# A change to a kernel

A Trainium2 kernel in raw Bass. Each change is traced through the code before it is run; then its result is given, and at the end why.

## The inputs

From the reference program:

~~~python
kernel_name = 'mk_gps_d1_gnn_r8_34b063'
~~~

The reference program's inputs, by name, type and shape:

~~~text
x: float32 [6250, 256]
src: int32 [206250]
dst: int32 [206250]
L0_gnn_W: float32 [256, 256]
L0_gnn_b: float32 [256]
L0_mix_w_qkv: float32 [1536, 256]
L0_mix_w_out: float32 [256, 512]
L0_mix_b_out: float32 [256]
L0_ffn_gate_w: float32 [256, 8]
L0_ffn_gate_b: float32 [8]
L0_ffn_w1: float32 [8, 256, 1024]
L0_ffn_b1: float32 [8, 1024]
L0_ffn_w2: float32 [8, 1024, 256]
L0_ffn_b2: float32 [8, 256]
~~~

## The kernel

This version passes the check below. Parts that the changes do not touch are left out, as marked.

~~~python
import concourse.bass as bass
import numpy as np
from concourse import mybir
from collections import namedtuple
from contextlib import ExitStack
F32 = mybir.dt.float32
F32R = mybir.dt.float32r
F16 = mybir.dt.float16
BF16 = mybir.dt.bfloat16
I32 = mybir.dt.int32
ALU = mybir.AluOpType
ACT = mybir.ActivationFunctionType
# ... lines 13 to 15 left out
D = 256
DC = D // P
E = 206250
NB = -(-N // P)
# ... lines 20 to 36 left out
assert ROW * NROW == E and SC * SP_ == NROW and EP >= TAIL > 0
# ... lines 38 to 43 left out
SLOTS = TILES // GROUP
# ... lines 45 to 50 left out
NE = 8
FF = 1024
FC = FF // P
CAP = -(-5 * N // (4 * NE))
CT = -(-CAP // P)
CROWS = CT * P
CLAST = CAP - (CT - 1) * P
CEVEN = -(-CAP // 2) * 2
HSCALE = 2048.0
TOKW = 2 * D
# ... lines 61 to 74 stand in the diff
ROW_PAIR = 3
assert 0 < NB % ROW_PAIR and 2 + NB // ROW_PAIR < KV_C
assert NB % EB == 0
KSTEP = 256.0
MIX_STEPS = 6
FIN_STEPS = MIX_STEPS + 1
GROUP_STEPS = 17
ROUTES = ((0, 8), (8, 15), (15, 21), (21, 23))
assert all(a[1] == b[0] for a, b in zip(ROUTES, ROUTES[1:])) and ROUTES[-1][1] == NQ - 1
ROUTE_W = 2 * max(b - a for a, b in ROUTES)
TINY = 1e-30
DG = D + NE
GROUPS = ((0, CT // 2), (CT // 2, CT // 4), (CT // 2 + CT // 4, CT - CT // 2 - CT // 4))
UPS = len(GROUPS) * FC
Y_STEPS = 2
NY = 4
NH = 4
XB = 6
GATHERED = (7, 13, 19)
# ... lines 94 to 107 stand in the diff
ROWS_LATE = {1: 2, 2: 3}
def finish_starts():
    starts = []
    for q in range(NQ - 1):
        ready = 0 if q in GATHERED else (AT_POS[2 * q + 1] + 2) * SLOTS
        starts.append(max([ready] + [s + GSPACE for s in starts[-1:]]))
    assert all(s % CG == 0 for s in starts) and all(starts[q] - starts[q - 1] == GSPACE for q in GATHERED)
    assert starts[NQ - 2] + 2 * SLOTS == len(DENSE) * SLOTS
    return starts
def build(nc, x, src, dst, gnn_w, gnn_b, w_qkv, w_out, b_out, gate_w, gate_b, w1, b1, w2, b2, out):
# ... lines 118 to 120 left out
    def sem(name):
        return ctx.enter_context(nc.semaphore(name))
# ... lines 123 to 133 left out
    reg_c = room(early, "reg_c", [P, 8832])
# ... lines 135 to 143 left out
    reg_d = sb("reg_d", [P, 3328])
    xn_all = reg_a[:, 0:NB * D].rearrange("p (t d) -> p t d", t=NB)
# ... lines 146 to 155 left out
    assert o <= NB * D
    WN = DC * FF
    h_all = reg_b[:, :].bitcast(F16).rearrange("p (l t d) -> p l t d", l=2, t=NB)
# ... lines 159 to 170 left out
    assert g + 1024 + D <= NB * D
# ... lines 172 to 175 left out
    src_raw = reg_c[:, 0:NT].bitcast(I32)
    lo16, hi16 = (reg_c[:, k * NT:(k + 1) * NT].bitcast(F16).rearrange("p (t w) -> p t w", w=2) for k in range(2))
    o = 2 * NT
    hi_i, lo_i = (reg_c[:, o + k * NT:o + (k + 1) * NT].bitcast(I32) for k in range(2))
    assert 2 * NT <= HBUF * (LOW + HIGH) * HT // 2
    oh_lo, oh_hi = [], []
    for _ in range(HBUF):
        oh_lo.append(reg_c[:, o:o + LOW * HT // 2].bitcast(F16).rearrange("p (t v) -> p t v", t=HT))
        o += LOW * HT // 2
        oh_hi.append(reg_c[:, o:o + HIGH * HT // 2].bitcast(F16).rearrange("p (t v) -> p t v", t=HT))
        o += HIGH * HT // 2
    next_row, next_col, fold = reg_c[:, o:o + P], reg_c[:, o + P:o + 2 * P], reg_c[:, o + 2 * P:o + 2 * P + LOW]
    o += 3 * P
    assert o <= 8832
# ... lines 190 to 196 stand in the diff
    o += 2 * SLOT
    x_keys = reg_c[:, o:o + SLOT].bitcast(F16).rearrange("p (w j) -> p w j", w=2)
    o += SLOT
    kT_all = [reg_c[:, o + 2 * k * SLOT:o + 2 * (k + 1) * SLOT].bitcast(F16).rearrange("p (w t u) -> p w t u", w=2, u=2)
              for k in range(3)]
    kT, x_kT = kT_all[0:2], kT_all[2]
    o += 6 * SLOT
    x_src, x_lo = (reg_c[:, o + j * SLOT:o + (j + 1) * SLOT].bitcast(I32) for j in range(2))
    o += 2 * SLOT
    key_i = reg_c[:, o:o + 2 * SLOT].bitcast(I32).rearrange("p (w j) -> p w j", w=2)
    o += 2 * SLOT
    def route_room(n):
        nonlocal o
        o += n
        return reg_c[:, o - n:o]
# ... lines 212 to 220 left out
    assert o <= 8832
# ... lines 222 to 226 left out
    b_out_at, b_out_hl = reg_d[:, o:o + P // 2].bitcast(F16), reg_d[:, o + P // 2:o + P // 2 + D // 2].bitcast(F16)
    assert o + P // 2 + D // 2 <= 3328
# ... lines 229 to 279 left out
    deg_rs = sb("deg_rs", [P, NB])
# ... lines 281 to 299 left out
    assert o <= 2048
    o = 2048
    over_rows = [over_room(2 * OVER * D).rearrange("p (m c d) -> p m c d", m=2, c=OVER) for _ in range(2)]
    assert o <= 4096
    over_sb = [rows[:, :, 0, :] for rows in over_rows]
# ... lines 305 to 366 left out
    head_set, head_cnt, row_set, rows_in = (
        sem("head_set"), sem("head_cnt"), sem("row_set"), sem("rows_in"))
    rows_ok, sums_set = sem("rows_ok"), sem("sums_set")
    edge_set, end_ready, degin_set, degT_ready, more_set, more_out = (
        sem(n) for n in ("edge_set", "end_ready", "degin_set", "degT_ready", "more_set", "more_out"))
    slots_in, key_int = sem("slots_in"), sem("key_int")
    hi_set, hist_out, deg_ready = sem("hi_set"), sem("hist_out"), sem("deg_ready")
    wT_ready, wT_out = sem("wT_ready"), sem("wT_out")
    hot_ready, hot_used, hist_done = sem("hot_ready"), sem("hot_used"), sem("hist_done")
    deg_rt, deg_ok = sem("deg_rt"), sem("deg_ok")
# ... lines 377 to 383 stand in the diff
    key_set, key_ready, key_out, tiles_set, tile_ready, tile_out = (
        sem(n) for n in ("key_set", "key_ready", "key_out", "tiles_set", "tile_ready", "tile_out"))
    agg_done, agg_out = sem("agg_done"), sem("agg_out")
    h_stored, idx_set, acc_out = sem("h_stored"), sem("idx_set"), sem("acc_out")
    x_done = sem("x_done")
    either = [sem(f"round_or_gather{n}") for n in range(9)]
    x_pool, x_in_s, x_dve, x_key, x_keyT, x_keyT_out, x_tiles, x_tile, x_tile_out = either
    acc_in = [[either[m * GACC + k] for k in range(GACC)] for m in range(2)]
    over_src_in, over_row_in, over_pe, over_set, sparse_dve = either[4:9]
    kvT_ready, kvT_out, xnT_st = sem("kvT_ready"), sem("kvT_out"), sem("xnT_st")
    kv_ready, kv_sq, k_out, kv_dve, kv_root, v_out, dots_done = (
        sem(n) for n in ("kv_ready", "kv_sq", "k_out", "kv_dve", "kv_root", "v_out", "dots_done"))
# ... lines 396 to 402 left out
    x_ld, xT_ld, slots_clear = sem("x_ld"), sem("xT_ld"), sem("slots_clear")
    fin_dve, fin_scaled = sem("fin_dve"), sem("fin_scaled")
    fin_mix, fin_relu, fin_ss, fin_nr, fin_var, fin_sd2, fin_xn2, fin_xn2T, fin_xn2T_out, fin_xn2_hi, fin_xn2_lo = (
        sem(n) for n in ("fin_mix", "fin_relu", "fin_ss", "fin_nr", "fin_var", "fin_sd2", "fin_xn2",
                         "fin_xn2T", "fin_xn2T_out", "fin_xn2_hi", "fin_xn2_lo"))
    fin_gate, tok_st, out_st = sem("fin_gate"), sem("tok_st"), sem("out_st")
    route_d, route_exp, route_hot, route_cum, slot_hot, slot_used, inv_added = (
        sem(n) for n in ("route_d", "route_exp", "route_hot", "route_cum", "slot_hot", "slot_used", "inv_added"))
# ... lines 411 to 418 left out
        sem(n) for n in ("xT_ready", "xT_hi_set", "xT_lo_set", "up_ready", "hid_full_set", "hid_hi_set", "hid_lo_set"))
    down_ready, y_read, y_scaled, y_dve, y_fixed, y_ready = (
        sem(n) for n in ("down_ready", "y_read", "y_scaled", "y_dve", "y_fixed", "y_ready"))
# ... lines 422 to 438 left out
    last_fin = Finish(
        one(D), halves(place_of(D)), one(D), one(D), one(D), one(TOKW), halves(reg_c[:, 0:D]),
        halves(reg_c[:, D:2 * D]), [place_of(D)], *(place_of(1) for _ in range(6)), [place_of(6)], one(2),
        bank[3][:, 0:D].rearrange("p (m d) -> p m d", m=1), halves(bank[5][:, 0:D]))
    rooms = iter(range(2 * D, LON))
    def of_three(n):
        at = [next(rooms) for _ in range(3 * n)]
        part = reg_c[:, at[0]:at[-1] + 1]
        return part.rearrange("p (m d) -> p m d", m=3) if n > 1 else part
    last_hot = of_three(NE // 2).rearrange("p m d -> p (m d)").bitcast(F16).rearrange("p (m e) -> p m e", m=3)
    last_route = Route(
        *(of_three(NE) for _ in range(5)), last_hot, *(of_three(1) for _ in range(8)),
        *(of_three(1).bitcast(I32) for _ in range(3)),
        *(reg_c[:, LON + k * P:LON + (k + n) * P].rearrange("p (m d) -> p m d", m=3) for k, n in ((0, 3),)),
        reg_c[:, LON + 3 * P:LON + 3 * P + 3 * NE * CT].rearrange("p (m d) -> p m d", m=3),
        reg_c[:, LON + 5 * P:LON + 8 * P].rearrange("p (m d) -> p m d", m=3),
# ... lines 455 to 473 left out
        at = p * SLOTS + s
        return [(q, at - starts[q]) for q in range(NQ - 1) if 0 <= at - starts[q] < 2 * SLOTS]
    def main_phase(eng, gnn, prepare, first, second, tail, sparse, group, ahead=None):
# ... lines 477 to 479 left out
        def pairs(with_rounds):
# ... lines 481 to 487 left out
            for i, (q0, q1) in enumerate(ROUTES[:-1]):
                with eng.Fori(max(q0, 1), q1) as q:
                    pair(q)
                group(i)
# ... lines 492 to 506 left out
    def kv_phase(eng, early_steps, pair, late_pair):
        early_steps()
        pair(0)
        with eng.Fori(0, KV_C // 2 - 1) as i:
            pair(i * 2 + 1, 1)
            pair(i * 2 + 2, 0)
        pair(KV_C - 1, 1)
        for i in range(KV_C, NQ + 1):
            late_pair(i, i % 2)
    def finish_slot(first, second, p, s):
        for q, at in active(p, s):
# ... lines 518 to 527 left out
    def head_cols(h):
        return slice(h * INNER, (h + 1) * INNER)
# ... lines 530 to 543 left out
    def h_tiles(q, half):
        first = sum(len(t) for p, t in H_LATE.items() if p < q)
        cut = H_TILES if q == NQ else len(H_LATE[q]) // 2
        return [(first + j, t) for j, t in enumerate(H_LATE[q]) if (j >= cut) == half]
# ... lines 548 to 569 left out
    def columns(g):
        t0, n = GROUPS[g]
        return slice(t0 * P, min((t0 + n) * P, CEVEN))
# ... lines 573 to 579 left out
    def _(sp):
# ... lines 581 to 590 left out
        for g, (t, n) in enumerate(XG):
# ... lines 592 to 594 left out
            sp.dma_start(xn_all[:, t:t + n, :],
                         x[t * P:(t + n) * P, :].rearrange("(t p) d -> p t d", p=P)).then_inc(x_in[g], 16)
        sp.dma_start(xn_all[0:LAST, NB - 1, :], x[(NB - 1) * P:N, :]).then_inc(x_in[3], 16)
# ... lines 598 to 608 left out
        def pair_rows(rows, q):
            first, n = q * (2 * P), 2 * P
            if blocks_of(q) == 1:
                n = LAST if rows is x or rows is out else P
            rows = rows[ds(first, n), :]
            return rows if blocks_of(q) == 1 else rows.rearrange("(m p) d -> p m d", m=2)
# ... lines 615 to 679 left out
    def _(pool):
        g = nc.gpsimd
        g.memset(src_raw[:, TAIL:NT], NPAD - 1).then_inc(pads_set, 1)
        g.memset(xn_all[:, NB - 1, :], 0.0).then_inc(pads_set, 1)
# ... lines 684 to 696 left out
        for half in range(2):
            at = slice(half * DH, (half + 1) * DH)
# ... lines 699 to 735 left out
        g.tensor_scalar(less16[:, :], ident[:, :], -1.0 / HSCALE, None, ALU.mult).then_inc(consts, 1)
# ... lines 737 to 740 left out
        def chain(ins):
            n_edge[0] += 1
            ins.then_inc(edge_pool, 1)
            pool.wait_ge(edge_pool, n_edge[0])
# ... lines 745 to 761 left out
        def starts_of(b0):
            at = slice(b0, b0 + EB)
            pool.wait_ge(sums_set, b0 + EB)
            chain(g.tensor_scalar(row_less[:, at], row_less[:, at], 0.5, None, ALU.mult))
            chain(g.tensor_tensor(edge_0[:, at], row_e[:, at], row_less[:, at], ALU.add))
# ... lines 767 to 774 left out
        chain(g.tensor_scalar(row_e[:, :], row_f[:, :], float(ROW), ROW / 2, ALU.mult, ALU.add))
# ... lines 776 to 784 left out
        def more(b, rounds):
            def work(r):
# ... lines 787 to 789 left out
                g.tensor_copy(x_at[:, :], at).then_inc(x_pool, 1)
                pool.wait_ge(x_pool, r * 3 + 1)
                apart(pool)
                g.tensor_scalar(x_next[:, :], x_at[:, :], float(SLOT), float(E), ALU.add, ALU.min).then_inc(x_pool, 1)
                pool.wait_ge(x_pool, r * 3 + 2)
                apart(pool)
                g.tensor_copy(at, x_next[:, :])
                g.tensor_copy(x_idx[:, :], x_next[:, :]).then_inc(x_pool, 1)
                pool.wait_ge(x_pool, r * 3 + 3)
                apart(pool)
                g.indirect_dma_start(out=x_src[:, :], out_offset=None, in_=src_table,
# ... lines 801 to 820 stand in the diff
            if with_rounds and not fixed(b, 0):
                more(b - 1, rounds_of(pool, b - 1))
        n_scattered = [0]
        def scatter_next():
            b = n_scattered[0]
            n_scattered[0] += 1
            i = next(i for i, (q0, q1) in enumerate(ROUTES) if b < 2 * q1)
            if b == 2 * ROUTES[i][0]:
                pool.wait_ge(slot_hot, i + 1)
            if b == 0:
                pool.wait_ge(slots_clear, 16)
# ... lines 832 to 836 left out
                                 in_=token[:, b, :], in_offset=None, bounds_check=NE * CROWS - 1, oob_is_err=False
                                 ).then_inc(placed, 16)
        def group(i):
            pool.wait_ge(slot_hot, i + 1)
            if i == 0:
                pool.wait_ge(slots_clear, 16)
            for b in range(2 * ROUTES[i][0], 2 * ROUTES[i][1]):
                scatter(b)
        def tail():
            more(NB - 1, rounds_of(pool, NB - 1))
# ... lines 847 to 864 stand in the diff
                pool.wait_ge(over_set, 3)
                for n in range(GB * OVER):
                    g.indirect_dma_start(out=over_src[:, n:n + 1], out_offset=None, in_=src_table,
                                         in_offset=bass.IndirectOffsetOnAxis(ap=over_edge[:, n:n + 1], axis=0)
                                         ).then_inc(over_src_in, 16)
            def over_fetch(i):
                pool.wait_ge(over_set, 4)
                if i:
                    pool.wait_ge(over_row_in, 16 * 2 * OVER * i)
                for m in range(2):
# ... lines 875 to 879 left out
            for i, q in enumerate(GATHERED):
# ... lines 881 to 883 left out
                for j in range(GROUNDS):
                    for m in range(2):
                        n = (i * GROUNDS + j) * 2 + m
                        if n == OVER_AT:
                            over_edges()
                        if (j, m) == (OVER_ROWS_AT, 0):
                            over_fetch(i)
                        if n % SCATTER_EACH == 0 and n_scattered[0] < min(
                                routed_at(GATHER_AT + GATHER_STEP * n), 2 * ROUTES[0][1]):
# ... lines 893 to 904 left out
            p = int(GATHER_AT + GATHER_STEP * len(GATHERED) * GROUNDS * 2)
# ... lines 906 to 911 left out
        main_phase(pool, gnn, lambda b, s: None, lambda q, s: None, lambda q, s: None, tail, sparse, group)
# ... lines 913 to 924 left out
        def low_w1(e):
            pool.wait_ge(w1_hi_set, e + 1)
            apart(pool)
            g.tensor_tensor(w1_lo[:, :, :], w1_raw, w1_hi[:, :, :].bitcast(F32), ALU.subtract).then_inc(w1_lo_set, 1)
# ... lines 929 to 932 left out
        def expert(e, k, more):
# ... lines 934 to 954 left out
            for group, (t0, n) in enumerate(GROUPS):
# ... lines 956 to 961 left out
                def add_rows():
                    for c in range(t0, t0 + n):
# ... lines 964 to 967 left out
                        if after and c > t0:
                            take(k, c - 1, gx_in[k][(c - 1) * 2 // CT])
                        store(c)
                    if after:
                        take(k, t0 + n - 1, gx_in[k][(t0 + n - 1) * 2 // CT])
                def empty_rows():
                    for c in range(t0, t0 + n):
# ... lines 975 to 977 left out
                def store_rows():
                    for c in range(t0, t0 + n):
                        store(c)
                    if group:
                        for c in range(t0, t0 + n):
                            pool.wait_ge(y_st[c % NY], 16 * NE * CT // NY)
                if more:
                    if_filled(pool, count, group, add_rows, ((y_ready, e * CT + t0, n),), empty_rows)
                else:
                    if_filled(pool, count, group, store_rows, ())
# ... lines 988 to 990 left out
    def _(act):
# ... lines 992 to 1011 left out
        def node_rows(t):
            return xn_all[:, ds(t, 1), :].rearrange("p a d -> p (a d)")
# ... lines 1014 to 1036 left out
        def high_T(q, k):
# ... lines 1038 to 1040 left out
            a.activation(turned[k][:, 0, 0:w, :], kvT_ps[:, 0:w * D].rearrange("p (m d) -> p m d", m=w), ACT.Copy,
                         scale=HSCALE).then_inc(kvT_out, 1)
        def low_T(q, k):
            w = blocks_of(q)
            act.wait_ge(kvT_ready, q * 2 + 2)
            a.activation(turned[k][:, 1, 0:w, :], kvT_ps[:, 0:w * D].rearrange("p (m d) -> p m d", m=w), ACT.Copy,
                         scale=HSCALE).then_inc(xnT_set, 1)
        def kv_squares(q, m):
            act.wait_ge(kv_ready, 2 if fixed(q, 0) and m == 0 else q * 4 + 2 * m + 1)
            a.activation(sq[:, m, 0:H, 0:DH], kv_ps[m][0][:, :].rearrange("p (h d) -> p h d", d=DH), ACT.Square,
                         scale=HSCALE ** -2)
            act.wait_ge(kv_ready, q * 4 + 2 * m + 2)
            a.activation(sq[:, m, H:2 * H, 0:DH], kv_ps[m][1][:, :].rearrange("p (h d) -> p h d", d=DH), ACT.Square,
                         scale=HSCALE ** -2).then_inc(kv_sq, 1)
        def kv_copies(q, m):
            a.activation(k_sb[:, m, :], kv_ps[m][0][:, :], ACT.Copy, scale=HSCALE ** -2).then_inc(k_out, 1)
            act.wait_ge(hw_ready, q * 2 + m + 1)
            apart(act)
            a.activation(node_rows(q * 2 + m), hw_ps, ACT.Copy).then_inc(hw_out, 1)
        def kv_roots(q, m):
            act.wait_ge(kv_dve, q * 2 + m + 1)
            at = slice(m * 2 * H, (m + 1) * 2 * H)
# ... lines 1063 to 1077 left out
        def kv_pair(q, k, rows=0):
# ... lines 1079 to 1086 left out
            if rows:
                row_sums((q - 1) * ROW_PAIR, rows)
            if fixed(q, NQ - 1):
                h_high(q, 0)
            if nxt is not None:
# ... lines 1092 to 1097 left out
                if fixed(q, KV_C):
# ... lines 1099 to 1102 left out
        def roots():
            act.wait_ge(deg_set, 1)
            a.activation(deg_sd[:, :], deg[:, :], ACT.Sqrt, scale=HSCALE ** 2).then_inc(deg_rt, 1)
            act.wait_ge(degin_set, 2)
            a.activation(in_sd[:, :], rin[:, :], ACT.Sqrt, scale=HSCALE ** 2).then_inc(deg_rt, 1)
        def h_high(q, half):
            for _, t in h_tiles(q, half):
                act.wait_ge(hw_out, t + 1)
                a.activation(h_all[:, 0, t, :], xn_all[:, t, :], ACT.Copy, scale=deg_rs[:, t:t + 1]).then_inc(h_hi, 1)
        def late_pair(q, k):
            kv_pair(q, k)
            if q == KV_C:
                act.wait_ge(deg_ok, 1)
# ... lines 1116 to 1119 left out
        def early_steps():
# ... lines 1121 to 1135 left out
            for h in range(2):
                act.wait_ge(unit_set, h + 1)
                a.activation(wkv_hl[:, 0, :, head_cols(h)], wkv_f[:, :, head_cols(h)], ACT.Copy, scale=HSCALE
# ... lines 1139 to 1144 left out
            a.activation(gw_hl[:, 0], gw_f, ACT.Copy, scale=HSCALE).then_inc(unit_hi, 1)
# ... lines 1146 to 1149 left out
        early_steps()
        kv_pair(0, 0)
        full = NB // ROW_PAIR
        with act.Fori(0, full // 2) as i:
            kv_pair(i * 2 + 1, 1, ROW_PAIR)
            kv_pair(i * 2 + 2, 0, ROW_PAIR)
        kv_pair(full + 1, 1, NB % ROW_PAIR)
        with act.Fori(full // 2 + 1, KV_C // 2) as i:
            for k in range(2):
                kv_pair(i * 2 + k, k)
# ... lines 1160 to 1166 stand in the diff
        def more(b, k, rounds):
            def work(r):
                act.wait_ge(x_keyT, r + 1)
                apart(act)
                a.activation(x_kT, twice(key_ps), ACT.Copy).then_inc(x_keyT_out, 1)
                for s in range(SLOTS):
                    act.wait_ge(x_tile, r * SLOTS + s + 1)
                    apart(act)
                    tile_evac(k, s, 0).then_inc(x_tile_out, 1)
# ... lines 1176 to 1182 stand in the diff
                act.wait_ge(tile_ready, b * SLOTS + s + 1)
                apart(act)
                tile_evac(k, s, s % len(tile_ps)).then_inc(tile_out, 1)
                if s == 2 and not last_block(b):
                    key_evac(b + 1, 1 - k)
                if fin:
                    fin(s)
            if not fixed(b, 0):
                more(b - 1, 1 - k, rounds_of(act, b - 1) if with_rounds else None)
        def prepare(b, s):
# ... lines 1193 to 1206 left out
            if (b, s) == (2, 8):
                act.wait_ge(mix_prep, MIX["mix_unit"])
                a.activation(mix_hl[:, 0], mix_f, ACT.Copy, scale=HSCALE).then_inc(mix_prep, 1)
# ... lines 1210 to 1222 left out
        def second(q, s):
# ... lines 1224 to 1227 left out
            if s == 4:
                act.wait_ge(fin_xn2, q + 1)
                a.activation(o.xn2_hl[:, 0, 0:w, :], o.tok[:, 0:w, 0:D], ACT.Copy, scale=HSCALE).then_inc(fin_xn2_hi, 1)
# ... lines 1231 to 1233 left out
        def group(i):
# ... lines 1235 to 1243 left out
        def tail():
            last_rounds = rounds_of(act, NB - 1)
            group(len(ROUTES) - 1)
# ... lines 1247 to 1259 left out
        def sparse():
# ... lines 1261 to 1264 left out
            for p in range(3, len(DENSE)):
                def fin(s):
                    if s == GROUP_AT.exps and p in group_pos:
                        group(group_pos.index(p))
# ... lines 1269 to 1274 left out
        main_phase(act, gnn, prepare, first, second, tail, sparse, group)
# ... lines 1276 to 1290 left out
        def expert(e, k, more):
# ... lines 1292 to 1321 left out
            for g, (t0, n) in enumerate(GROUPS):
                if_filled(act, count, g, lambda: scale(g), ((y_scaled, e * CT + t0, n),))
# ... lines 1324 to 1329 left out
    def _(pe):
        t_ = nc.tensor
        def transpose2(out_ps, rows):
            for c in range(DC):
                ins = t_.transpose(out_ps[:, c * P:(c + 1) * P], rows[:, c * P:(c + 1) * P], ident[:, :])
# ... lines 1335 to 1417 left out
        def thirds(out_ps, m, right, left=xnT_t, begun=False):
            for n, (lx, lw) in enumerate(HALVES):
                for c in range(DC):
                    ins = t_.matmul(out_ps, left[:, lx, m, c * P:(c + 1) * P], right(lw, c), start=(n + c == 0 and not begun),
# ... lines 1422 to 1430 left out
        def hw_rows(q, k, m):
            if fixed(q, 0) and m == 0:
                pe.wait_ge(unit_lo, 3)
            else:
                pe.wait_ge(hw_out, q * 2 + m)
            thirds(hw_ps, m, lambda l, c: gw_hl[:, l, c, :], turned[k]).then_inc(hw_ready, 1)
        def kv_sums(q, m):
            pe.wait_ge(k_out, q * 2 + m + 1)
            pe.wait_ge(v_out, q * 2 + m + 1)
            for h in range(H):
                at = slice(h * DH, (h + 1) * DH)
# ... lines 1442 to 1461 left out
        def hist_pair(q, k=0):
            def beside(place):
                if place not in HPLACES:
                    return
                n = HPLACES.index(place)
# ... lines 1467 to 1472 left out
        def degrees():
            pe.wait_ge(hist_out, 1)
            for half in range(2):
                ins = t_.matmul(deg_ps[half * LOW:(half + 1) * LOW, :], fold, hist_sb[:, half:HIGH:2], start=True, stop=True)
# ... lines 1477 to 1480 left out
        def keys_T(lo, hi):
            for w, of in enumerate((lo, hi)):
                for half in range(2):
                    ins = t_.matmul(key_ps[half * 64:half * 64 + 64, w, :], of, ident16[:, half * 64:half * 64 + 64],
# ... lines 1485 to 1489 left out
        def late_pair(q, k):
            def beside(n):
                if (q, n) == (KV_C, 0):
                    for s in range(HS - HLEAD, HS):
                        hist(s, s % HBUF, s == HS - 1)
                if (q, n) == (KV_C, 1):
                    degrees()
                if (q, n) == (KV_C, 3):
# ... lines 1498 to 1532 left out
        def sum_up(k, parts, first=False, last=False):
            for h in parts:
                for half in range(2):
                    ins = t_.matmul(agg_ps[k][:, 0:D], AT[k][:, h, :], h_all[:, half, h, :],
                                    start=(first and h + half == 0), stop=(last and h == NB - 1 and half == 1))
# ... lines 1538 to 1557 left out
        def gnn_slot(b, k, s, fin, with_rounds):
# ... lines 1559 to 1561 left out
            apart(pe)
            build(s // CG, s, s % len(tile_ps)).then_inc(tile_ready, 1)
            if s == 2 and not last_block(b):
                fin(-1)
                block_keys(b + 1, 1 - k)
            if not fixed(b, 0) and sum_part(s):
                if s == 1:
                    pe.wait_ge(tile_out, b * SLOTS + len(tile_ps))
                    apart(pe)
                    pe.wait_ge(agg_out, b)
# ... lines 1572 to 1578 stand in the diff
            fin(s)
        def gnn(b, k, fin, with_rounds=True):
            for s in range(SLOTS):
                gnn_slot(b, k, s, fin, with_rounds)
            if not fixed(b, 0) and with_rounds:
                more(b - 1, 1 - k, rounds_of(pe, b - 1))
        def first(q, s):
            w, o = blocks_of(q), fin_of(q)
            if s == 6:
                if fixed(q, 0):
                    pe.wait_ge(mix_prep, MIX["mix_set"])
                elif not fixed(q, NQ):
                    pe.wait_ge(gate_out, q)
                pe.wait_ge(xT_ld, (q + 1) * 16)
                for m in range(w):
                    t_.matmul(o.mix_ps[:, m, :], b_out_at, b_out_hl, start=True, stop=False)
                    ins = thirds(o.mix_ps[:, m, :], m, lambda l, c: mix_hl[:, l, c, 0:D], o.xnT, True)
                ins.then_inc(fin_mix, 1)
        def second(q, s):
            w, o = blocks_of(q), fin_of(q)
            if s == 10:
                pe.wait_ge(fin_xn2_lo, q + 1)
                for l in range(2):
                    for m in range(w):
                        for c in range(DC):
                            at = slice(c * P, (c + 1) * P)
# ... lines 1605 to 1617 left out
        def group(i, keys=None):
# ... lines 1619 to 1649 left out
        def tail():
            last_rounds = rounds_of(pe, NB - 1)
            first(NQ - 1, 6)
            group(len(ROUTES) - 1)
# ... lines 1654 to 1674 left out
        def sparse():
# ... lines 1676 to 1705 left out
            for p in range(3, len(DENSE)):
                b = p + GB
                for s in range(SLOTS):
# ... lines 1709 to 1711 left out
                    def fin(place_):
                        if place_ < 0 and p in (4, 5):
                            pe.wait_ge(over_set, p - 2)
                        if place_ < 0 and p - 1 in group_pos:
                            pe.wait_ge(slot_hot, group_pos.index(p - 1) + 1)
                    gnn_slot(b, p % 2, s, fin, False)
                    if s == GROUP_AT.count and p in group_pos:
                        group(group_pos.index(p), b + 2)
# ... lines 1720 to 1723 left out
                    for q, at in active(p, s):
                        if at == MIX_AT:
                            first(q, 6)
                        if at == SLOTS + 10 and q + 1 in GATHERED:
                            pe.wait_ge(over_set, 6 + 2 * GATHERED.index(q + 1))
                        if at >= SLOTS:
                            second(q, at - SLOTS)
        main_phase(pe, gnn, prepare, first, second, tail, sparse, group, last_sums)
# ... lines 1732 to 1744 left out
        def expert(e, k, more):
# ... lines 1746 to 1748 left out
            def up(g):
# ... lines 1750 to 1752 left out
                for f in range(FC):
                    fs = slice(f * P, (f + 1) * P)
# ... lines 1755 to 1763 left out
            def down(g):
                if g:
                    pe.wait_ge(hid_lo_set, e * UPS + (g + 1) * FC + NH)
                for c in range(GROUPS[g][0], sum(GROUPS[g])):
                    w = min(P, CAP - c * P)
                    at = slice(c * P, c * P + w)
# ... lines 1770 to 1783 left out
            for g, (t0, n) in enumerate(GROUPS):
                if_filled(pe, count, g, lambda: down(g), ((down_ready, e * CT + t0, n),))
# ... lines 1786 to 1790 left out
    def _(dve):
# ... lines 1792 to 1808 left out
        def marks(out, iota, keys, op):
            rows, tiles, n = out.shape
            shape = [rows, tiles, n // 2, 2]
# ... lines 1812 to 1826 left out
        def early_steps():
            wkv_heads = wkv_f.rearrange("p c (h d) -> p c h d", d=DH)
            for s in range(HFIRST + HLEAD):
# ... lines 1830 to 1844 left out
                if s == 3:
# ... lines 1846 to 1852 left out
                    for h in range(2):
                        dve.wait_ge(unit_hi, h + 1)
                        v_.scalar_tensor_tensor(wkv_hl[:, 1, :, head_cols(h)], wkv_f[:, :, head_cols(h)], HSCALE,
                                                wkv_hl[:, 0, :, head_cols(h)], ALU.mult, ALU.subtract).then_inc(unit_lo, 1)
# ... lines 1857 to 1860 left out
                if s == 4:
                    dve.wait_ge(unit_hi, 3)
                    v_.scalar_tensor_tensor(gw_hl[:, 1], gw_f, HSCALE, gw_hl[:, 0], ALU.mult, ALU.subtract
# ... lines 1864 to 1872 left out
        def variances(q, m):
            at = slice(m * 2 * H, (m + 1) * 2 * H)
            dve.wait_ge(kv_sq, q * 2 + m + 1)
            v_.tensor_reduce(out=kv_var[:, at], in_=sq[:, m, :, :], op=ALU.add, axis=AX.X).then_inc(kv_dve, 1)
        def scaled_v(q, m):
            at = slice(m * 2 * H, (m + 1) * 2 * H)
# ... lines 1879 to 1882 left out
            v_.scalar_tensor_tensor(sc, kv_rs[:, m * 2 * H:m * 2 * H + H], HSCALE ** -2,
# ... lines 1884 to 1901 left out
        def hist_pair(q, _=0):
            def beside(place):
                if place not in HPLACES:
                    return
                k, first = HPLACES.index(place), HFIRST + HLEAD
# ... lines 1907 to 1916 left out
        def block_ends():
            dve.wait_ge(end_ready, 1)
            v_.tensor_tensor(deg_in[:, :], end_ps, edge_0[:, 0:NB], ALU.subtract).then_inc(degin_set, 1)
# ... lines 1920 to 1922 left out
        def keys(b, k, n=None):
# ... lines 1924 to 1929 left out
            v_.scalar_tensor_tensor(key_t[k][:, 0, :], iota_k[:, :], deg_k[:, ds(b, 1)], key_i[:, 0, :], ALU.subtract, ALU.max)
            v_.tensor_copy(key_t[k][:, 1, :], key_i[:, 1, :]).then_inc(key_set, 1)
        def rounds():
# ... lines 1933 to 1936 left out
            left = inv_acc[0:NB, 0:P]
            link(v_.tensor_scalar(left, degT_ps, -float(GROUNDS), 0.0, ALU.add, ALU.max))
            link(v_.tensor_reduce(out=over_all[:, :], in_=left, op=ALU.add, axis=AX.X))
# ... lines 1940 to 1943 left out
        def degrees(k):
# ... lines 1945 to 1954 left out
            if k == 3:
                dve.wait_ge(deg_rt, 1)
                v_.reciprocal(deg_rs[:, :], deg_sd[:, :]).then_inc(deg_ok, 1)
                keys_begin()
        def keys_begin():
            dve.wait_ge(deg_rt, 2)
            v_.reciprocal(rin[:, :], in_sd[:, :]).then_inc(deg_ok, 1)
# ... lines 1962 to 1966 left out
            dve.wait_ge(deg_ok, 1)
# ... lines 1968 to 1971 left out
        def late_pair(q, _):
            def beside(k):
                if q == KV_C:
# ... lines 1975 to 1984 left out
            if q == KV_C:
# ... lines 1986 to 1995 left out
        def h_low(q, half):
            for n, t in h_tiles(q, half):
                dve.wait_ge(h_hi, n + 1)
                v_.scalar_tensor_tensor(h_all[:, 1, t, :], xn_all[:, t, :], deg_rs[:, t:t + 1], h_all[:, 0, t, :],
                                        ALU.mult, ALU.subtract).then_inc(h_lo, 1)
        def mix_input():
            dve.wait_ge(dots_done, NB + 2)
            link(v_.memset(bd_sb, 0.0))
            for half in range(2):
                r = slice(half * DH, (half + 1) * DH)
# ... lines 2006 to 2010 left out
        def more(b, rounds):
            def work(r):
                dve.wait_ge(x_in_s, r * 16 + 16)
                left = deg_k[:, ds(b, 1)]
# ... lines 2015 to 2020 left out
                step(v_.tensor_scalar(left, left, -KSTEP * SLOT, -KSTEP / 2, ALU.add, ALU.max))
                step(v_.tensor_scalar(x_lo[:, :], x_src[:, :], P - 1, None, ALU.bitwise_and))
                apart(dve)
                step(v_.scalar_tensor_tensor(x_keys[:, 0, :], iota_k[:, :], left, x_lo[:, :], ALU.subtract, ALU.max))
# ... lines 2025 to 2079 left out
        def gather_rows(i, chain):
# ... lines 2081 to 2084 left out
            v_.tensor_tensor(gat_pad, iota_k[:, :].unsqueeze(1).to_broadcast(shape),
                             deg_k[:, b:b + 2].unsqueeze(2).to_broadcast(shape), ALU.subtract)
            chain(v_.tensor_scalar(gat_hi, src_b, 7, None, ALU.logical_shift_right))
            v_.tensor_scalar(gat_pad, gat_pad, 0.0, float(2 * NPAD), ALU.is_gt, ALU.mult)
            chain(v_.scalar_tensor_tensor(row, row, float(NB), gat_hi, ALU.mult, ALU.add))
            chain(v_.tensor_tensor(row, row, gat_pad, ALU.max))
            v_.tensor_scalar(row, row, float(NPAD - 1), None, ALU.min).then_inc(idx_set, 1)
        def over_split():
            for i, q in enumerate(GATHERED):
                degs, at = deg_in[:, 2 * q:2 * q + 2], slice(2 * i, 2 * i + 2)
# ... lines 2095 to 2143 left out
        def prepare(b, c):
# ... lines 2145 to 2157 left out
            if (b, c) == (2, 1):
                dve.wait_ge(mix_prep, MIX["mix_rt"])
                link(v_.reciprocal(mix_inv, mix_bc[:, :]))
                v_.tensor_scalar(mix_bc[:, :], mix_bc[:, :], HSCALE ** -2, None, ALU.mult)
                link(v_.tensor_tensor(b_out_bc[:, :], b_out_bc[:, :], mix_inv[:, 0:D], ALU.mult))
                link(v_.tensor_scalar(b_out_hl, b_out_bc[:, :], HSCALE, None, ALU.mult))
                low = slice(64, P)
                v_.scalar_tensor_tensor(b_out_hl[low, :], b_out_bc[low, :], HSCALE, b_out_hl[low, :], ALU.mult, ALU.subtract)
# ... lines 2166 to 2169 left out
            if (b, c) == (2, 3):
                dve.wait_ge(mix_prep, MIX["mix_hi"])
                v_.scalar_tensor_tensor(mix_hl[:, 1], mix_f, HSCALE, mix_hl[:, 0], ALU.mult, ALU.subtract
# ... lines 2173 to 2207 left out
        def second(q, c, sparse=False):
            w, o = blocks_of(q), fin_of(q)
            if c == 0:
# ... lines 2211 to 2216 left out
                for m in range(w):
                    ins = v_.tensor_scalar(o.tok[:, m, 0:D], o.tok[:, m, D:2 * D], o.mv[:, m, 0:1], o.rstd[:, m:m + 1],
                                           ALU.subtract, ALU.mult)
                ins.then_inc(fin_xn2, 1)
            if c == 1:
                dve.wait_ge(fin_xn2_hi, q + 1)
                v_.scalar_tensor_tensor(o.xn2_hl[:, 1, 0:w, :], o.tok[:, 0:w, 0:D], HSCALE, o.xn2_hl[:, 0, 0:w, :],
                                        ALU.mult, ALU.subtract).then_inc(fin_xn2_lo, 1)
            if c == 3:
                assert n[0] == FIN_STEPS, n
# ... lines 2227 to 2234 left out
        def group_choose(i):
# ... lines 2236 to 2248 left out
            v_.tensor_tensor(diff, log, each(top), ALU.subtract).then_inc(route_d, 1)
# ... lines 2250 to 2256 left out
        def group_route(i):
# ... lines 2258 to 2276 left out
            assert n_group[0] == (i + 1) * GROUP_STEPS, n_group
        def last_choose():
# ... lines 2279 to 2285 left out
            v_.tensor_tensor(diff, logits_, top.unsqueeze(2).to_broadcast([P, w, NE]), ALU.subtract).then_inc(route_d, 1)
# ... lines 2287 to 2321 left out
        def group(i):
            group_choose(i)
            group_route(i)
        def tail():
# ... lines 2326 to 2329 left out
            group(len(ROUTES) - 1)
# ... lines 2331 to 2344 left out
        def sparse():
# ... lines 2346 to 2354 left out
            for p in range(3, len(DENSE)):
                b = p + GB
                def fin(c):
# ... lines 2358 to 2361 left out
                    if c * CG == GROUP_AT.choose and p in group_pos:
                        group_choose(group_pos.index(p))
                    if c * CG == GROUP_AT.route and p in group_pos:
                        group_route(group_pos.index(p))
                    if c == 2 and p - 2 < len(GATHERED):
                        gather_rows(p - 2, sparse_chain)
                    for at, step in (((3, 0), over_split), ((3, 3), over_before), ((4, 3), over_edges), ((OVER_IDX, 0), over_rows_at)):
# ... lines 2369 to 2373 left out
                    for q, at in active(p, c * CG):
                        if q in GATHERED:
                            done = (acc_out, 2 * GATHERED.index(q) + 2)
                        else:
                            done = (agg_out, AT_POS[2 * q + 1] + GB + 3)
                        if at == 0 and q in GATHERED:
                            dve.wait_ge(fin_relu, before[q] + 1)
                            gathered(GATHERED.index(q), q, gs_of[q])
# ... lines 2382 to 2386 left out
        main_phase(dve, gnn, prepare, first, second, tail, sparse, group)
        dve.wait_ge(inv_added, 2)
        n_inv = [len(ROUTES) * GROUP_STEPS]
        def chain(ins):
            n_inv[0] += 1
            ins.then_inc(slot_dve, 1)
            dve.wait_ge(slot_dve, n_inv[0])
        in_slot = inv_acc[:, 0:NE * CT]
        chain(v_.tensor_scalar(inv_m[:, :], in_slot, 0.0, float(2 * N), ALU.is_equal, ALU.mult))
# ... lines 2396 to 2398 left out
        for k in range(NY):
            chain(v_.memset(y_out[k], 0.0))
        def low_rows(e, ps):
            for p in ps:
                at = slice(p * 2 * P, (p + 1) * 2 * P)
                dve.wait_ge(xT_hi_set, e * XG2 + p + 1)
                v_.tensor_tensor(xT_lo[:, :, at], bank[XB + p % 2][:, :].rearrange("p (c n) -> p c n", c=DC),
                                 xT_hi[:, :, at].bitcast(F32), ALU.subtract).then_inc(xT_lo_set, 1)
# ... lines 2407 to 2410 left out
        v_.tensor_tensor(w1_lo[:, :, :], w1_raw, w1_hi[:, :, :].bitcast(F32), ALU.subtract).then_inc(w1_lo_set, 1)
        low_rows(0, (1,))
        def expert(e, k, more):
            count = filled(e, dve)
            def low_hidden(g):
                at = columns(g)
                for f in range(FC):
                    dve.wait_ge(hid_hi_set, e * UPS + g * FC + f + 1)
                    v_.tensor_tensor(hid_lo[:, f, at], hid_full[f % NH][:, 0:at.stop - at.start],
                                     hid_hi[:, f, at].bitcast(F32), ALU.subtract).then_inc(hid_lo_set, 1)
                    if fixed(e, 0) and g == 0 and f in ROWS_LATE:
                        low_rows(0, (ROWS_LATE[f],))
                    if g == 0 and f in (1, 3):
                        half = slice((f // 2) * (FC // 2), (f // 2 + 1) * (FC // 2))
                        dve.wait_ge(w2_hi_set, e + 1)
                        v_.tensor_tensor(w2_lo[:, half, :], w2_raw[:, half, :], w2_hi[:, half, :].bitcast(F32),
                                         ALU.subtract).then_inc(w2_lo_set, 1)
# ... lines 2428 to 2454 left out
            def rows(g):
                t0, n = GROUPS[g]
                for c in range(t0, t0 + n + 1):
                    if c < t0 + n:
# ... lines 2459 to 2463 left out
                    if c > t0:
# ... lines 2465 to 2470 left out
            for g, (t0, n) in enumerate(GROUPS):
                if_filled(dve, count, g, lambda: rows(g), (
                    (y_read, e * CT + (t0 + 2), n), (y_dve, (e * CT + t0) * Y_STEPS, n * Y_STEPS),
                    (y_fixed, e * CT + t0, n)))
# ... lines 2475 to 2491 left out
~~~

## The check

Each version is built for the chip and then run in the instruction-level simulator with its race detector on. The run must end, and the outputs must be finite and agree with the reference within bounds. A version can fail by a data race, a semaphore race, a deadlock, NaN or inf, wrong values, a read of memory that it has not written, or a refusal by the build. The simulator fills memory that was never written with NaN and refuses most reads of bytes that still belong to an earlier tile.

## Change 1, to the kernel above

~~~diff
--- before.py
+++ after.py
@@ -61,14 +61,14 @@
 NQ = NB // 2
 EPS = 1e-5
 KV_C = 22
-H_LATE = {KV_C: (21, 22, 23, *range(24, 35)), KV_C + 1: (*range(35, 40), *range(9)), NQ: (9, 10, 11, *range(40, NB))}
-H_POOL = range(12, 21)
+H_LATE = {KV_C: (*range(21, 35),), KV_C + 1: (*range(35, 40), *range(9)), NQ: (*range(9, 21), *range(40, NB))}
+H_ORDER = [t for ts in H_LATE.values() for t in ts]
 N_LATE = sum(len(t) for t in H_LATE.values())
-H_TILES = 3
+H_TILES = 4
 N_TILES = N_LATE - len(H_LATE[NQ]) + H_TILES
 HPLACES = (0, 2)
 assert HFIRST + HBUF + HBUF * KV_C + HLEAD == HS and KV_C + 2 == NQ
-assert sorted((*H_POOL, *(t for ts in H_LATE.values() for t in ts))) == [*range(NB)]
+assert sorted(H_ORDER) == [*range(NB)]
 assert all(t < 2 * q + 2 for q, ts in H_LATE.items() for t in ts)
 G_PAIR, G_FIRST = 5, 3
 EB = 7
@@ -94,14 +94,14 @@
 GB = 2 * len(GATHERED)
 GROUNDS = 36
 OVER = 2
-OVER_AT, OVER_IDX, OVER_ROWS_AT = 30, 8, 30
+OVER_AT, OVER_IDX, OVER_ROWS_AT = 40, 8, 30
 OVER_MARKS, OVER_SUMS, OVER_COPY = 16, 8, 5
 GACC = 2
 GSPACE = 24
-GATHER_AT, GATHER_STEP = 2.5, 0.15
+GATHER_AT, GATHER_STEP = 1.0, 0.15
 SCATTER_EACH, SCATTER_BLOCK = 3, 5
 HG = 7
-H_GROUPS = (3, 4, 0, 2, 5, 6, 1)
+H_STAGES = ((3, 4), (0,), (1, 2, 5, 6))
 DENSE = [b for b in range(NB) if b // 2 not in GATHERED]
 AT_POS = {b: p for p, b in enumerate(DENSE)}
 assert NB % HG == 0 and HG * D <= 2048 and GROUNDS % GACC == 0 and GROUNDS <= SLOT
@@ -190,7 +190,6 @@
     lo_ring = [reg_c[:, k * LON:(k + 1) * LON].bitcast(F16).rearrange("p (t v) -> p t v", t=CHUNK)
                for k in range(RING + 1)]
     o = (RING + 1) * LON
-    h_left = reg_c[:, o:o + 2 * D].rearrange("p (m d) -> p m d", m=2)
     xn2_hl = reg_c[:, o:o + 2 * D].bitcast(F16).rearrange("p (l m d) -> p l m d", l=2, m=2)
     o += 2 * D
     key_t = [reg_c[:, o + k * SLOT:o + (k + 1) * SLOT].bitcast(F16).rearrange("p (w j) -> p w j", w=2) for k in range(2)]
@@ -377,7 +376,7 @@
     deg_set = sem("deg_set")
     ln_act, ln_var, ln_rec, ln_bias, xn_set = (sem(n) for n in ("ln_act", "ln_var", "ln_rec", "ln_bias", "xn_set"))
     edge_pool = sem("edge_pool")
-    h_hi, h_lo, h_pool = sem("h_hi"), sem("h_lo"), sem("h_pool")
+    h_hi, h_lo = sem("h_hi"), sem("h_lo")
     dve_pre, gw_in = sem("dve_pre"), sem("gw_in")
     xnT_set, hw_ready, hw_out = sem("xnT_set"), sem("hw_ready"), sem("hw_out")
     passed, base_set, kv_v = sem("passed"), sem("base_set"), sem("kv_v")
@@ -801,20 +800,9 @@
                                      in_offset=bass.IndirectOffsetOnAxis(ap=x_idx[:, 0:1], axis=0)
                                      ).then_inc(x_in_s, 16)
             more_rounds(pool, rounds, work)
-        def h_part(tiles):
-            for t in tiles:
-                left = h_left[:, t % 2, :]
-                chain(g.tensor_scalar(left, xn_all[:, t, :], deg_rs[:, t:t + 1], None, ALU.mult))
-                chain(g.tensor_copy(h_all[:, 0, t, :], left))
-                g.tensor_tensor(h_all[:, 1, t, :], left, h_all[:, 0, t, :], ALU.subtract).then_inc(h_pool, 1)
-                if t > H_POOL[0]:
-                    pool.wait_ge(h_pool, t - H_POOL[0])
         chain(g.memset(b_out_at, 0.0))
         for half in range(2):
             chain(g.memset(b_out_at[half * 64:half * 64 + 1, :], HSCALE))
-        pool.wait_ge(deg_ok, 1)
-        pool.wait_ge(hw_out, H_POOL[-1] + 1)
-        h_part(H_POOL)
         pool.wait_ge(end_ready, 1)
         pool.wait_ge(more_out, 1)
         def gnn(b, k, fin, with_rounds=True):
@@ -847,18 +835,21 @@
             group(len(ROUTES) - 1)
         def sparse():
             rows = h_rows.rearrange("(p t) d -> p t d", t=NB)
-            pool.wait_ge(h_pool, len(H_POOL))
             stored = 0
-            for ready, groups in ((26, H_GROUPS[0:4]), (N_LATE, H_GROUPS[4:])):
-                pool.wait_ge(h_lo, ready)
-                for t0 in (HG * i for i in groups):
-                    g.dma_start(out=rows[:, t0:t0 + HG, :], in_=h_all[:, 0, t0:t0 + HG, :]).then_inc(h_stored, 16)
-                stored += 16 * len(groups)
+            def made(group):
+                return 1 + max(H_ORDER.index(tile) for tile in range(HG * group, HG * group + HG))
+            for groups in H_STAGES:
+                for i in groups:
+                    at = slice(HG * i, HG * i + HG)
+                    pool.wait_ge(h_hi, made(i))
+                    g.dma_start(out=rows[:, at, :], in_=h_all[:, 0, at, :]).then_inc(h_stored, 16)
+                    stored += 16
                 pool.wait_ge(h_stored, stored)
-                for t0 in (HG * i for i in groups):
-                    g.dma_start(out=rows[:, t0:t0 + HG, :], in_=h_all[:, 1, t0:t0 + HG, :], accum_op=ALU.add
-                                ).then_inc(h_stored, 16)
-                stored += 16 * len(groups)
+                for i in groups:
+                    at = slice(HG * i, HG * i + HG)
+                    pool.wait_ge(h_lo, made(i))
+                    g.dma_start(out=rows[:, at, :], in_=h_all[:, 1, at, :], accum_op=ALU.add).then_inc(h_stored, 16)
+                    stored += 16
             pool.wait_ge(h_stored, stored)
             landed = [[0] * GACC for m in range(2)]
             def over_edges():
@@ -1160,7 +1151,6 @@
         for i in range(KV_C, NQ + 1):
             late_pair(i, i % 2)
         act.wait_ge(h_lo, N_TILES)
-        act.wait_ge(h_pool, 1)
         def tile_evac(k, s, bk):
             return a.activation(AT[k].rearrange("p h (w t) -> p h w t", w=2)[:, :, :, s * GROUP:(s + 1) * GROUP],
                                 tile_ps[bk][:, 0:GROUP * 2 * NB].rearrange("p (t w h) -> p h w t", w=2, t=GROUP), ACT.Copy)
@@ -1176,7 +1166,7 @@
             more_rounds(act, rounds, work)
         def gnn(b, k, fin, with_rounds=True):
             if fixed(b, 1):
-                act.wait_ge(h_pool, len(H_POOL))
+                act.wait_ge(h_lo, N_LATE)
                 act.wait_ge(more_out, 1)
                 act.wait_ge(deg_ok, 2)
             for s in range(SLOTS):
@@ -1572,7 +1562,6 @@
                     apart(pe)
                     if fixed(b, 1):
                         pe.wait_ge(h_lo, N_LATE)
-                        pe.wait_ge(h_pool, len(H_POOL))
                 ins = sum_up(1 - k, sum_part(s), True, not with_rounds)
                 if s == SLOTS - 1 and not with_rounds:
                     ins.then_inc(agg_done, 1)
~~~

### Trace

1. Hunks in order.
 - Constants: `H_LATE` absorbs tiles 12..20, `H_POOL` goes, `H_ORDER` appears, `H_TILES` becomes 4.
 - `OVER_AT` becomes 40, `GATHER_AT` 1.0; `H_GROUPS` becomes `H_STAGES`.
 - `h_left` view in `reg_c` removed.
 - Semaphore `h_pool` removed.
 - Pool: `h_part` removed with its waits on `deg_ok` and `hw_out`.
 - Pool `sparse`: stores of `h_all` to `h_rows` per group, gated on `h_hi`, then on `h_lo`.
 - ACT: wait on `h_pool` removed before the first block; in block 1 the `h_pool` wait becomes `h_lo >= N_LATE`.
 - PE: `h_pool` wait in block 1 removed.

2. Constants. `NQ = KV_C + 2 = 24` and `NB % 7 == 0` with `NQ = NB // 2` give NB = 49. The lists hold 14 tiles (21..34), 14 (35..39, 0..8) and 21 (9..20, 40..48): 49 in all, each once, so the sort assertion holds. `t < 2 * q + 2` has limits 46, 48 and 50 against maxima 34, 39 and 48. `N_LATE` = 49 and `N_TILES` = 49 - 21 + 4 = 32. All build assertions on these pass.

3. `h_left` and offsets. The old line did not advance `o`; `xn2_hl` took the same bytes and then did `o += 2 * D`. Nothing moves, and no space grows.

4. Who now makes tiles 12..20? `h_high` and `h_low` iterate `h_tiles(q, half)`, with `first` = 28 for q = 24 and cut 4. Half 0 is (28,9), (29,10), (30,11), (31,12); half 1 is 17 tiles, (32,13) to (48,48). ACT waits `hw_out >= t + 1` and increments `h_hi`; DVE waits `h_hi >= n + 1` and increments `h_lo`. Counts match `H_ORDER`. ACT writes `xn_all` itself in `kv_copies`, and waits on `deg_ok` 1 in `late_pair` at KV_C before `deg_rs` is needed here. Pool's two removed waits, `deg_ok >= 1` and `hw_out >= 21`, are therefore matched on the ACT side before it writes these `h_all` tiles, and DVE follows through `h_hi`. The earlier tenants of those bytes are no less ordered than before.

5. Does an AT write hit an `xn_all` tile still being read? AT holds 49 x 128 fp16 per partition = 3136 fp32, or 12.25 tiles of 256. The old gates (31 late tiles ending at 11, plus the first Pool tile, 12) fit AT[0] spanning tiles 0..12 and AT[1] tiles 12..24; the declarations of AT are left out. For AT[0], `act.wait_ge(h_lo, N_TILES)` = 32 means DVE finished index 31, tile 12. Tile 13 starts at 3328, past 3136. For AT[1], `act.wait_ge(h_lo, N_LATE)` = 49 covers 13..20, and 21..24 came with index 0..3. ACT's own reads are covered by the same two waits, because DVE raises each `h_lo` only after waiting for its `h_hi`. This closes.

6. Can that new ACT wait block itself? Before block 1, ACT needs all 49 `h_lo`, so ACT must have issued `h_high(24, 1)` and DVE `h_low(24, 1)` without needing block 1 of ACT. The call sites are in left-out lines. What is printed: PE waits for the same 49 at slot 1 of block 1, after waiting `tile_out >= SLOTS + len(tile_ps)`, so ACT must have served the tiles of block 0 before PE reaches that wait. A call early in block 0 is safe; one inside ACT's block 1 would hang. Nothing printed puts it there; this stays as residual risk.

7. PE. `pe.wait_ge(h_lo, N_LATE)` with N_LATE = 49 now covers every tile that `sum_up` reads, high half included because each `h_lo` follows its `h_hi`. The dropped `h_pool` wait is subsumed.

8. Pool stores. `made(3)` = 7, `made(4)` = 14, `made(0)` = 26 (tile 6 at index 25), `made(1)` = 33 (tile 13 at 32), `made(2)` = 40, `made(5)` = 42 (tile 41 at 41), `made(6)` = 49. Each is the last index in its group plus one; both producers count in that order if halves and q ascend, which DVE's `n + 1` waits already rely on. So each DMA reads finished bytes.

9. `h_stored` by stage. Stage 1: two plain stores, wait 32, two accumulates to 64. Stage 2: one store, wait 80, one accumulate to 96. Stage 3: four stores, wait 160, four accumulates to 224, wait 224. Each wait equals every increment issued so far, so no later DMA can fill for an earlier one. The Trainium skill's DMA page says an accumulate needs a wait for the earlier DMA on the same bytes; 32, 80 and 160 give it. Groups touch disjoint t ranges of `rows`. The total equals the old 14 x 16 = 224.

10. Pool's removed waits as protection for `reg_c`. The next Pool work on the rounds path is `more`, writing `x_src` and small tiles, in bytes that histogram buffers may share. `end_ready` and `more_out` remain. `more_out` follows DVE's `rounds`, which uses `degT_ps`; the placement of that transpose on PE relative to `degrees()` is left out. On the sparse path Pool begins with stores that read `h_all` only. `chain` counts itself through `n_edge`, so dropping its links shifts no constant that is printed.

11. Gather timing. Old over-edge position 2.5 + 0.15 x 30 = 7.0; new 1.0 + 0.15 x 40 = 7.0, before `OVER_IDX` 8. `over_fetch(0)` falls at n = 60, after n = 40, so `over_edges` is issued first. It waits `over_set` 4, made by DVE at position 8, whose input is Pool's n = 40 DMAs: no cycle. `routed_at` now sees smaller positions, so each scatter among the gathers is issued at a later n and waits `slot_hot` no earlier. The end value goes from int(34.9) = 34 to int(33.4) = 33, inside 43 dense blocks.

12. Weighing. No printed line gives a race or a wrong count. The riskiest new access is ACT's AT[1] evacuation over tiles 13..20, closed by `act.wait_ge(h_lo, N_LATE)`. That same wait carries the only real doubt, a hang through an unseen call site; the `reg_c` reuse is a lesser one. The forecast is a pass.

Verdict before the run: it passes the check (chance of passing: 80 in 100).

### Result

The version failed with a data race.

~~~text
RaceCondition: Single-core race (core 0)
READ(reg_d) without proper synchronization with prior op WRITE(reg_d) which is Pool instruction #168, but this READ is only synchronized with Pool instructions through #160.
Prior Instruction I-718 :  PL Memset out=[dt.float16@reg_d_set+6272:[[6656, 128], [1, 128]]] mode=Const constant=0  update:S[edge_pool]++1
Current Instruction I-20996 :  PE Matmult wait:S[xT_ld]>=16 out=[dt.float32@bank7_set:[[512, 128], [1, 256]]] in=[dt.float16@reg_d_set+6400:[[6656, 128], [1, 256]], dt.float16@reg_d_set+6272:[[6656, 128], [1, 128]]] start_tensor_calc=True stop_tensor_calc=False tile_size=(128, 128) tile_position=(0, 0) 
~~~

## Trying a fix

The READ is PE's matmul in `first`, with `b_out_at` as its stationary operand: in the message its wait is `xT_ld` >= 16, so q = 0. The WRITE is Pool #168, `chain(g.memset(b_out_at, 0.0))`. PE is ordered only through Pool #160. The `edge_pool` increment is waited on by Pool's own `chain`; `mix_set` orders the `b_out_hl` side. Previously `h_part` followed all three `b_out_at` memsets, so PE's `h_pool` wait in block 1 covered them as well. The change deleted that wait; step 7 counted only `h_all` tiles. The two HSCALE memsets are exposed likewise. A repair needs a Pool signal after all three, waited on by PE. Waiting at the deleted wait's place precedes every `first` and restores the order passed on through PE.

~~~diff
--- before.py
+++ after.py
@@ -377,5 +377,5 @@
     ln_act, ln_var, ln_rec, ln_bias, xn_set = (sem(n) for n in ("ln_act", "ln_var", "ln_rec", "ln_bias", "xn_set"))
     edge_pool = sem("edge_pool")
-    h_hi, h_lo = sem("h_hi"), sem("h_lo")
+    h_hi, h_lo, b_out_set = sem("h_hi"), sem("h_lo"), sem("b_out_set")
     dve_pre, gw_in = sem("dve_pre"), sem("gw_in")
     xnT_set, hw_ready, hw_out = sem("xnT_set"), sem("hw_ready"), sem("hw_out")
@@ -803,5 +803,5 @@
         chain(g.memset(b_out_at, 0.0))
         for half in range(2):
-            chain(g.memset(b_out_at[half * 64:half * 64 + 1, :], HSCALE))
+            g.memset(b_out_at[half * 64:half * 64 + 1, :], HSCALE).then_inc(b_out_set, 1)
         pool.wait_ge(end_ready, 1)
         pool.wait_ge(more_out, 1)
@@ -1563,4 +1563,5 @@
                     if fixed(b, 1):
                         pe.wait_ge(h_lo, N_LATE)
+                        pe.wait_ge(b_out_set, 2)
                 ins = sum_up(1 - k, sum_part(s), True, not with_rounds)
                 if s == SLOTS - 1 and not with_rounds:
~~~

The zero memset stays chained before both row memsets, so `b_out_set` at 2 means all three have landed, and PE waits for it before `first`. The new semaphore takes the place of `h_pool`. No cycle arises: the old wait needed later Pool work. Two fewer `edge_pool` increments would matter only to an absolute count in a left-out line. The larger risk is a later race among the gathers that this fault hid; a pass is still likelier. Chance of passing: 80 in 100.

The patched version passed the check.

The run ended without a race: the new semaphore supplies the order that was missing. The patched version was not run on a chip. The wait stands where the deleted one stood, ahead of the first read; that it precedes each `first`, and that `mix_set` orders `b_out_hl`, rests partly on left-out lines. The two row memsets lose their `chain` waits on Pool. ACT's deleted wait on Pool before the first block is not put back, and the check did not miss it.

## Why change 1 failed

What decides the case is that an unordered write and read is a race. The message applies that rule, and the Trainium skill's architecture page agrees that engines synchronise only through semaphores. Before the change, the order came as a by-product of a wait meant for `h_all` tiles.

On a chip nothing guarantees the order, though PE comes much later; whether a stale read occurs is not run.

The trace in hindsight. Step 7 went wrong: "The dropped `h_pool` wait is subsumed." It assumed the semaphore carried nothing beyond the tiles. Step 10 did look at Pool's removed work, but asked only about `reg_c`, and noted that `chain` "counts itself" without asking which other engine needs that order. The memsets of `b_out_at` stand directly above the deleted waits in the diff, and `first` prints the read after its `mix_prep` and `xT_ld` waits. The `mix_prep` steps that are printed are on ACT and DVE, and show no wait for those memsets. Listing Pool's writes before the first `h_pool` increment, and their readers, would have shown it.

Step 12's "No printed line gives a race or a wrong count" falls with it, and so does its claim that the `h_lo` wait carries "the only real doubt". The hang doubted in step 6 was not borne out: the patched version keeps the same `h_lo` wait and ended. The counts in steps 2, 8, 9 and 11 recount correctly.

To carry over. When a change deletes a wait on another engine, list everything that the raising engine wrote or read before the increment, and check that each conflicting access which the wait had ordered is still ordered after it, directly or through other waits.
